# A change to a kernel

A Trainium2 kernel in Tile for eight cores. Each change is traced through the code before it is run; then its result is given, and at the end why.

## The inputs

From the reference program:

~~~python
kernel_name = 'mk_adj_resnorm_d4_adj_r2_f84c0d'
~~~

The reference program's inputs, by name, type and shape, before any split over the cores:

~~~text
x: bfloat16 [4096, 128]
adj: bfloat16 [4096, 4096]
L0_gnn_w_global: bfloat16 [1]
L0_gnn_w_local: bfloat16 [4096]
L0_gnn_W_agg: bfloat16 [128, 128]
L1_gnn_H_v: bfloat16 [128, 1]
L2_gnn_W1: bfloat16 [128, 16]
L2_gnn_W2: bfloat16 [16, 128, 128]
L2_gnn_b: bfloat16 [16, 128]
L3_gnn_W: bfloat16 [128, 128]
L3_gnn_b: bfloat16 [128]
~~~

## The kernel

This version passes the check below. Lines that stand in the diff are not repeated here, as marked.

~~~python
import concourse.bass as bass
from concourse import mybir
from concourse.masks import make_identity
AF = mybir.ActivationFunctionType
OP = mybir.AluOpType
AX = mybir.AxisListType
ET = mybir.EngineType
BF = mybir.dt.bfloat16
F32 = mybir.dt.float32
U16 = mybir.dt.uint16
# ... lines 11 to 19 stand in the diff
def kernel(tc, ins, outs):
    nc = tc.nc
    pid = nc.sync.partition_id()
    with tc.sbuf_pool(name="const", bufs=1) as cp, tc.sbuf_pool(name="work", bufs=1) as wk, \
            tc.psum_pool(name="psum", bufs=1) as pp:
        with tc.manual_schedule():
            body(tc, nc, pid, ins, outs, cp, wk, pp)
def body(tc, nc, pid, ins, outs, cp, wk, pp):
    x, adj, out = ins["x"], ins["adj"], outs[0]
    act, dve, pool, pe, sp = nc.scalar, nc.vector, nc.gpsimd, nc.tensor, nc.sync
    A = cp.tile([128, 8, 4, 512], BF, name="A")
    AT = cp.tile([128, 32, 512], BF, name="AT")
    MK = cp.tile([128, 2, 32, 256], BF, name="MK")
    ZE = cp.tile([128, 2, 32, 256], BF, name="ZE")
    xs = cp.tile([128, 16, 2, 128], BF, name="xs")
    xo = cp.tile([128, 4, 128], BF, name="xo")
    sc_all = cp.tile([128, 8, 4], F32, name="sc_all")
    x1_all = cp.tile([128, 2, 8, 2, 129], BF, name="x1_all")
    z_all = cp.tile([128, 2, 8, 2, 129], BF, name="z_all")
    def as_rows(t):
        return t[:].rearrange("p h r q f -> p (h r q f)")[:, 0:4096].rearrange(
            "p (h r q f) -> p h r q f", h=2, r=8, q=2)
    x3_all, o_all = as_rows(x1_all), as_rows(z_all)
# ... lines 43 to 51 stand in the diff
    b2 = cp.tile([16, 128], BF, name="b2")
    w3 = cp.tile([128, 128], BF, name="w3")
    hb = cp.tile([128, 128], BF, name="hb")
# ... lines 55 to 75 stand in the diff
    load_x(8, 12)
    load_a(4)
    load_x(12, 16)
    sp.dma_start(out=xo[:].rearrange("p (h q) f -> p h q f", h=2),
                 in_=x[bass.ds(pid * 512, 512), :].rearrange("(h p q) f -> p h q f", h=2, q=2))
    load_a(5)
    sp.dma_start(out=wagg[:], in_=ins["L0_gnn_W_agg"][:, :])
    sp.dma_start(out=hb[:], in_=ins["L1_gnn_H_v"][:, :].rearrange("f o -> (o f)").partition_broadcast(128))
    load_a(6)
    load_a(7)
    sp.dma_start(out=w3[:], in_=ins["L3_gnn_W"][:, :])
    sp.dma_start(out=w1[:], in_=ins["L2_gnn_W1"][:, :])
    sp.dma_start(out=b2[:], in_=ins["L2_gnn_b"][:, :])
    sp.dma_start(out=b3[:], in_=ins["L3_gnn_b"][:].partition_broadcast(128))
    sp.dma_start(out=w2[:], in_=ins["L2_gnn_W2"].rearrange("k c f -> c k f"))
    idb = cp.tile([128, 128], BF, name="idb")
# ... lines 92 to 110 stand in the diff
        sems = iter(cc.sems)
        def send(dst, src, pat=GATHER):
            sem = next(sems)
            inc = cc.remote_dma_broadcast_einops(dst, src, remote_sem=sem, repeat=pat)
            return lambda: cc.wait_inc(sem, inc, acquire=[dst])
        sg = wk.tile([128, 5], F32, name="sg")
        s = wk.tile([128, 4], F32, name="s")
        s2 = wk.tile([128, 4], F32, name="s2")
        hc = wk.tile([128, 128], F32, name="hc")
        hm = wk.tile([128, 1], F32, name="hm")
# ... lines 121 to 129 stand in the diff
            for q in range(2):
                for b in range(4):
                    pe.transpose(p[:, q, b, :], A[:, u // 2, b, 256 * (u % 2) + q:256 * (u % 2) + 256:2], idb[:])
            dst = AT[:, 2 * u:2 * u + 2, :].rearrange("p k (b i) -> p k b i", b=4)
            if u < 15:
                act.copy(dst, p[:])
            else:
                act.copy(dst[:, 0], p[:, 0])
                dve.tensor_copy(dst[:, 1], p[:, 1])
        def layer0(u):
            for q in range(2):
# ... lines 141 to 166 stand in the diff
            if u >= 2:
# ... lines 168 to 182 stand in the diff
                dve.tensor_scalar(hc[:], hb[:], hm[:, 0:1], None, OP.subtract)
                for b in range(4):
                    pool.tensor_scalar(base[:, b], xo[:, b], s2[:, b:b + 1], 0.0, OP.mult, OP.add)
        layer0(14)
        layer0(15)
        pa = [bank(1 + h, [128, 2, 128], F32, f"pa{h}") for h in range(2)]
        for h in range(2):
            cols = slice(256 * h, 256 * h + 256)
            dve.tensor_tensor(gb[:, cols], g[:, cols], sB[:, cols], OP.mult)
            for q in range(2):
                b = 2 * h + q
                pe.matmul(pa[h][:, q], lhsT=gb[:, b * 128:(b + 1) * 128], rhs=wagg[:],
                          start=(q == 0), stop=True, skip_group_check=True)
        for h in range(2):
            dve.scalar_tensor_tensor(y[:, 2 * h:2 * h + 2], pa[h][:], 0.0, base[:, 2 * h:2 * h + 2], OP.max, OP.add)
        def ln_stats(y, bs, name):
            n = len(bs)
            st = wk.tile([128, n, 6], F32, name=name + "st")
            mv = wk.tile([128, n, 2], F32, name=name + "mv")
            rs = wk.tile([128, n], F32, name=name + "rs")
            nm = wk.tile([128, n], F32, name=name + "nm")
            for i, b in enumerate(bs):
                dve.bn_stats(st[:, i], y[:, b])
            for i in range(n):
                dve.bn_aggr(mv[:, i], st[:, i])
            return mv, rs, nm
        def ln_rstd(mv, rs):
            act.activation(rs[:], mv[:, :, 1], AF.Ln, bias=epst[:, 0:1])
            act.activation(rs[:], rs[:], AF.Exp, scale=-0.5)
        def ln_shift(mv, rs, nm):
            dve.scalar_tensor_tensor(nm[:], mv[:, :, 0], -1.0, rs[:], OP.mult, OP.mult)
        def ln_apply(dst, y, bs, rs, nm, engines):
            for i, b in enumerate(bs):
                e = engines[i]
                if e == "a":
                    act.activation(dst(b), y[:, b], AF.Identity, scale=rs[:, i:i + 1], bias=nm[:, i:i + 1])
                else:
                    eng = dve if e == "v" else pool
# ... lines 221 to 248 stand in the diff
        x3f = x1f
        ob = wk.tile([128, 4, 128], BF, name="ob")
        y2 = wk.tile([128, 4, 128], F32, name="y2")
        y3 = y4 = y2
        rec = wk.tile([128, 4], F32, name="rec")
        nT = wk.tile([16, 512], BF, name="nT")
        x2T = wk.tile([128, 512], BF, name="x2T")
# ... lines 256 to 318 stand in the diff
                mrow = fb.tile([128, 4], F32, name="mrow")
                dgt = fb.tile([128, 128], F32, name="dgt")
                rm = fb.tile([128, 4], F32, name="rm")
                ef = fb.tile([128, 4, 128], BF, name="ef")
                eT = fb.tile([128, 4, 128], BF, name="eT")
                xs32 = xs[:].rearrange("p u q f -> p (u q f)").bitcast(F32)
                acc = xs32[:, 0:516].rearrange("p (b f) -> p b f", b=4)
                zf = xs32[:, 516:1028].rearrange("p (b f) -> p b f", b=4)
                pen = xs32[:, 1028:1540].rearrange("p (b f) -> p b f", b=4)
                sP = bank(4, [128, 128], F32, "sP")
                tP = bank(5, [128, 4, 128], BF, "tP")
                oP = [bank(6 + h, [128, 2, 256], F32, f"oP{h}") for h in range(2)]
                A6 = A[:].rearrange("p r b (h c q) -> p r b h c q", h=2, q=2)
                def true_logits(r, b):
                    dve.tensor_scalar(dgt[:], idf[:], sc_all[:, bass.ds(r, 1), b], None, OP.mult)
                    pe.matmul(sP[:], lhsT=ones[:], rhs=dgt[:], start=True, stop=True)
                    a = A6[:, bass.ds(r, 1), :, b // 2, :, b % 2].rearrange("p r b c -> p (r b) c")
                    dve.tensor_scalar(pen, a, 0.0, -3e38, OP.is_equal, OP.mult)
                    for i in range(4):
                        dve.tensor_tensor(zf[:, i], a[:, i], sP[:], OP.mult)
                    dve.tensor_tensor(zf, zf, pen, OP.add)
                dve.memset(mrow[:], -1e38)
                dve.memset(acc, 0.0)
                with tc.For_i(0, 8, 1) as r:
                    for b in range(4):
                        true_logits(r, b)
                        dve.tensor_reduce(rm[:], zf, AX.X, OP.max)
                        dve.tensor_tensor(mrow[:], mrow[:], rm[:], OP.max)
                dve.tensor_scalar(mrow[:], mrow[:], -1.0, None, OP.mult)
                with tc.For_i(0, 8, 1) as r:
                    for b in range(4):
                        true_logits(r, b)
                        for i in range(4):
                            act.activation(ef[:, i], zf[:, i], AF.Exp, bias=mrow[:, i:i + 1])
                            pe.transpose(tP[:, i], ef[:, i], idb[:])
                        dve.tensor_copy(eT[:], tP[:])
                        xv = x1_all[:, b // 2, bass.ds(r, 1), b % 2, :].rearrange("p r f -> p (r f)")
                        for i in range(4):
                            pe.matmul(oP[i // 2][:, i % 2, 0:129], lhsT=eT[:, i], rhs=xv,
                                      start=(i % 2 == 0), stop=True, skip_group_check=True)
                        for h in range(2):
                            dve.tensor_tensor(acc[:, 2 * h:2 * h + 2], acc[:, 2 * h:2 * h + 2], oP[h][:, :, 0:129], OP.add)
# ... lines 361 to 496 stand in the diff
        w_x3 = []
        for h in range(2):
            bs = (2 * h, 2 * h + 1)
            dve.scalar_tensor_tensor(y3[:, 2 * h:2 * h + 2], acc2[h][:, :, 0:128], 0.0,
                                     x2f[:, 2 * h:2 * h + 2], OP.max, OP.add)
            mv, rs, nm = ln_stats(y3, bs, f"l2{h}")
            ln_rstd(mv, rs)
            ln_shift(mv, rs, nm)
            ln_apply(lambda b: x3b[:, b], y3, bs, rs, nm, "va")
            w_x3.append(send(x3_all[:, h], x3b[:, 2 * h:2 * h + 2]))
            dve.tensor_copy(rsum[:, 2 * h:2 * h + 2], acc2[h][:, :, 128])
            ln_apply(lambda b: x3f[:, b], y3, bs, rs, nm, "pp")
        for w in w_x3:
            w()
        for b in ball:
            dve.scalar_tensor_tensor(base3[:, b], b3[:], rsum[:, b:b + 1], x3f[:, b], OP.mult, OP.add)
        g3 = [bank(4 + h, [128, 256], F32, f"g3{h}") for h in range(2)]
        def spmm3(jh, ih):
            for r in range(8):
                for qj in range(2):
                    t = 4 * r + 2 * jh + qj
                    pe.matmul(g3[ih][:], lhsT=x3_all[:, jh, r, qj, :], rhs=AT[:, t, 256 * ih:256 * ih + 256],
                              start=(jh == 0 and r == 0 and qj == 0), stop=(jh == 1 and r == 7 and qj == 1))
        spmm3(0, 0)
        spmm3(0, 1)
        spmm3(1, 0)
        outr = out.rearrange("(r h p q) f -> h p r q f", r=8, h=2, q=2)
        w_o = []
        for h in range(2):
            bs = (2 * h, 2 * h + 1)
            cols = slice(256 * h, 256 * h + 256)
            dve.tensor_copy(yb[:, cols], g3[h][:])
            if h == 0:
                spmm3(1, 1)
            p4 = bank(6 + h, [128, 2, 128], F32, f"p4{h}")
            for q in range(2):
                b = 2 * h + q
                pe.matmul(p4[:, q], lhsT=yb[:, b * 128:(b + 1) * 128], rhs=w3T[:],
                          start=(q == 0), stop=True, skip_group_check=True)
            dve.tensor_tensor(y4[:, 2 * h:2 * h + 2], p4[:], base3[:, 2 * h:2 * h + 2], OP.add)
            mv, rs, nm = ln_stats(y4, bs, f"l3{h}")
            ln_rstd(mv, rs)
            ln_shift(mv, rs, nm)
            ln_apply(lambda b: ob[:, b], y4, bs, rs, nm, "va")
            w_o.append(send(o_all[:, h], ob[:, 2 * h:2 * h + 2]))
        for h in range(2):
            w_o[h]()
            sp.dma_start(out=outr[h], in_=o_all[:, h])
~~~

## The check

Each version is built for the chip and then run in the instruction-level simulator with its race detector on. The run must end, and the outputs must be finite and agree with the reference within bounds. A version can fail by a data race, a semaphore race, a deadlock, NaN or inf, wrong values, a read of memory that it has not written, or a refusal by the build. The simulator fills memory that was never written with NaN and refuses most reads of bytes that still belong to an earlier tile. Tile gives a tile its slot at its first write; tiles of one tag take their slots in the order in which the code first writes them, while other ready work may be reordered; a deadlock over slots is found when the kernel is built. The race detector takes semaphore waits and drains, with what follows from them, as order. Queue order serves between TensorE's matmuls and transposes, except in the row-tile case below; on another engine it does not order a compute instruction's write after an earlier compute instruction's read, whatever the distance. It also counts as data races, when nothing orders them, two engines on one PSUM bank and 32-partition quadrant, reads included; two matmuls from different row tiles of one tiling mode into one bank and quadrant; and two Pool instructions in which different Q7 cores both read or both write the same 16 partitions, the cores being counted from each operand's start partition. A wait on an engine's compute instruction covers its earlier compute instructions. Most reads of SBUF or PSUM bytes last written under another tensor's name are refused, padding included.

## Change 1, to the kernel above

~~~diff
--- before.py
+++ after.py
@@ -11,9 +11,10 @@
 I32 = mybir.dt.int32
 EPS = 1e-5
 RING = ("core_a", "core_b", "hbm")
-SAFE_LOGIT = 6.0
-MUL, SUB = (3, 4, 5), (0, 1, 2, 6, 7)
-POOL_SLOTS = (7, 10, 11, 15, 18, 19, 22, 23, 26, 27, 30, 31)
+SUM_LO, SUM_HI = 0.007, 8000.0
+POOL_MUL = ((0, 1, 2), (0, 1, 2))
+DVE_MUL = ((), (3, 4))
+SPLIT_Z = (6, 7)
 GATHER = "R p q f -> S p R q f"
 def input_shard_spec():
     return {"adj": (RING, None), "L0_gnn_w_local": (RING,)}
@@ -43,9 +44,7 @@
     scr = ZE[:, 1].rearrange("p t i -> p (t i)")
     scf32 = scr.bitcast(F32)
     base = scf32[:, 0:512].rearrange("p (b f) -> p b f", b=4)
-    dg = scf32[:, 512:1024].rearrange("p (b f) -> p b f", b=4)
-    sB = scf32[:, 1024:1536]
-    mx = scr[:, 4096:6144].bitcast(U16)
+    sB = scf32[:, 512:1024]
     wagg = cp.tile([128, 128], BF, name="wagg")
     w1 = cp.tile([128, 16], BF, name="w1")
     w2 = cp.tile([128, 16, 128], BF, name="w2")
@@ -55,21 +54,27 @@
     b3 = cp.tile([128, 128], BF, name="b3")
     wl = cp.tile([128, 4], BF, name="wl")
     wg = cp.tile([128, 1], BF, name="wg")
+    wlB = cp.tile([128, 512], BF, name="wlB")
     def bank(i, shape, dt, name):
         return pp.tile(shape, dt, name=name, tag=f"b{i}")
+    act.preload_act_table_set("natural_log_exp_and_others")
     xr = x.rearrange("(u p q) f -> p u q f", u=16, q=2)
     ar = adj.rearrange("(h p q) j -> p h q j", h=2, q=2)
-    def load_a(r):
+    def load_a(r, c0=0, c1=512):
         for h in range(2):
-            sp.dma_start(out=A[:, r, 2 * h:2 * h + 2], in_=ar[:, h, :, 512 * r:512 * r + 512])
+            eng = act if h and r == 0 else sp
+            eng.dma_start(out=A[:, r, 2 * h:2 * h + 2, c0:c1], in_=ar[:, h, :, 512 * r + c0:512 * r + c1])
     def load_x(u0, u1):
         sp.dma_start(out=xs[:, u0:u1], in_=xr[:, u0:u1])
-    load_a(0)
+    load_a(0, 0, 256)
+    load_a(0, 256, 512)
+    load_x(0, 2)
     load_a(1)
-    load_x(0, 4)
+    load_x(2, 4)
     sp.dma_start(out=wl[:].rearrange("p (h q) -> p h q", h=2),
                  in_=ins["L0_gnn_w_local"].rearrange("(h p q) -> p h q", h=2, q=2))
     sp.dma_start(out=wg[:], in_=ins["L0_gnn_w_global"][:].partition_broadcast(128))
+    sp.dma_start(out=wlB[:], in_=ins["L0_gnn_w_local"][:].partition_broadcast(128))
     load_a(2)
     load_x(4, 8)
     load_a(3)
@@ -92,19 +97,17 @@
     idf = cp.tile([128, 128], F32, name="idf")
     ones = cp.tile([128, 128], F32, name="ones")
     epst = cp.tile([128, 1], F32, name="epst")
-    okv = cp.tile([128, 1], F32, name="okv")
     x1b = wk.tile([128, 4, 129], BF, name="x1b")
     zb = wk.tile([128, 4, 129], BF, name="zb")
     dve.memset(ZE[:, 0, 0:2], 0.0)
     dve.memset(ones[:], 1.0)
     dve.memset(epst[:], EPS)
-    dve.memset(okv[:], 1.0)
     make_identity(nc, idb[:])
     make_identity(nc, idf[:])
     pool.memset(x1b[:, :, 128:129], 1.0)
     pool.memset(zb[:, :, 128:129], 1.0)
     warm = bank(1, [128, 512], F32, "warm")
-    for i in range(6):
+    for i in range(5):
         pe.matmul(warm[:], lhsT=ZE[:, 0, 0, 0:128], rhs=ZE[:, 0, 0:2, :].rearrange("p t i -> p (t i)"), start=True, stop=True)
     with tc.collective(replica_groups=[list(range(8))], sems=9,
                        shared_outs=[sc_all[:], x1_all[:], z_all[:]]) as cc:
@@ -121,9 +124,6 @@
         gb = wk.tile([128, 512], BF, name="gb")
         w3T = wk.tile([128, 128], BF, name="w3T")
         y = wk.tile([128, 4, 128], F32, name="y")
-        amf = wk.tile([128, 1], F32, name="amf")
-        mx1 = wk.tile([128, 1], U16, name="mx1")
-        AU = A[:].bitcast(U16)
         g = bank(0, [128, 512], F32, "g")
         def transposes(u):
             p = bank(4 + u % 4, [128, 2, 4, 128], BF, "tp")
@@ -141,26 +141,29 @@
                 pe.matmul(g[:], lhsT=xs[:, u, q, :], rhs=AT[:, 2 * u + q, :],
                           start=(u == 0 and q == 0), stop=(u == 15 and q == 1))
         def mask(r):
-            mk = MK[:, :, 4 * r:4 * r + 4].rearrange("p h t i -> p t h i")
-            at = AT[:, 4 * r:4 * r + 4].rearrange("p t (h i) -> p t h i", h=2)
-            if r in MUL:
-                dve.tensor_scalar(mk, at, 0.0, None, OP.not_equal)
+            for h in range(2):
+                mk, at = MK[:, h, 4 * r:4 * r + 4], AT[:, 4 * r:4 * r + 4, 256 * h:256 * h + 256]
+                if r in POOL_MUL[h] + DVE_MUL[h]:
+                    dve.tensor_scalar(mk, at, 0.0, None, OP.not_equal)
+                else:
+                    dve.tensor_scalar(mk, at, 0.0, -1.0, OP.is_equal, OP.mult)
+        def sigmoids(step):
+            if step == 0:
+                dve.tensor_scalar(sg[:, 0:4], wl[:], -1.0, 87.0, OP.mult, OP.min)
+                dve.tensor_scalar(sg[:, 4:5], wg[:], -1.0, 87.0, OP.mult, OP.min)
+                dve.tensor_scalar(sB.rearrange("p (h q i) -> p h q i", h=2, q=2),
+                                  wlB[:].rearrange("p (h i q) -> p h q i", h=2, q=2), -1.0, 87.0, OP.mult, OP.min)
+            elif step == 1:
+                act.activation(sg[:], sg[:], AF.Exp)
+                act.activation(sB, sB, AF.Exp)
             else:
-                dve.tensor_scalar(mk, at, 0.0, -1.0, OP.is_equal, OP.mult)
-        def fold(r):
-            rows = lambda r: AU[:, r].rearrange("p b j -> p (b j)")
-            dve.tensor_tensor(mx, rows(0) if r == 1 else mx, rows(r), OP.max)
-        def sigmoids():
-            dve.tensor_scalar(sg[:, 0:4], wl[:], -1.0, 87.0, OP.mult, OP.min)
-            dve.tensor_scalar(sg[:, 4:5], wg[:], -1.0, 87.0, OP.mult, OP.min)
-            act.activation(sg[:], sg[:], AF.Exp)
-            dve.tensor_scalar(sg[:], sg[:], 1.0, None, OP.add)
-            dve.reciprocal(sg[:], sg[:])
-            dve.tensor_scalar(s[:], sg[:, 0:4], sg[:, 4:5], None, OP.mult)
-            dve.tensor_scalar(s2[:], s[:], -1.0, 2.0, OP.mult, OP.add)
-            for b in range(4):
-                pool.tensor_scalar(dg[:, b], idf[:], s[:, b:b + 1], 0.0, OP.mult, OP.add)
-        ps = None
+                dve.tensor_scalar(sg[:], sg[:], 1.0, None, OP.add)
+                dve.reciprocal(sg[:], sg[:])
+                dve.tensor_scalar(s[:], sg[:, 0:4], sg[:, 4:5], None, OP.mult)
+                dve.tensor_scalar(s2[:], s[:], -1.0, 2.0, OP.mult, OP.add)
+                dve.tensor_scalar(sB, sB, 1.0, None, OP.add)
+                dve.reciprocal(sB, sB)
+                dve.tensor_scalar(sB, sB, sg[:, 4:5], None, OP.mult)
         for u in range(16):
             r = u // 2
             transposes(u)
@@ -168,15 +171,8 @@
                 layer0(u - 2)
             if u % 2 == 0 and r >= 1:
                 mask(r - 1)
-            if u % 2:
-                if r >= 1:
-                    fold(r)
-            if u == 5:
-                sigmoids()
-            if u == 9:
-                ps = bank(1, [128, 512], F32, "ps")
-                pe.matmul(ps[:], lhsT=ones[:], rhs=dg.rearrange("p b i -> p (b i)"), start=True, stop=True)
-                act.copy(sB, ps[:])
+            if u in (5, 7, 9):
+                sigmoids((u - 5) // 2)
             if u == 13:
                 dve.tensor_reduce(hm[:], hb[:], AX.X, OP.add)
                 dve.tensor_scalar(hm[:], hm[:], 1.0 / 128, None, OP.mult)
@@ -221,28 +217,26 @@
                     eng.tensor_scalar(dst(b), y[:, b], rs[:, i:i + 1], nm[:, i:i + 1], OP.mult, OP.add)
         x1f = wk.tile([128, 4, 128], F32, name="x1f")
         sco = wk.tile([128, 4], F32, name="sco")
-        junk = wk.tile([128, 128], F32, name="junk")
+        junk = wk.tile([128, 4, 128], BF, name="junk")
         sraw = wk.tile([128, 4], F32, name="sraw")
         ball = (0, 1, 2, 3)
         mv0, rs0, nm0 = ln_stats(y, ball, "l0")
         ln_rstd(mv0, rs0)
         for b in range(4):
-            dve.tensor_tensor_reduce(junk[:], y[:, b], hc[:], 1.0, 0.0, OP.mult, OP.add, sraw[:, b:b + 1])
+            dve.tensor_tensor_reduce(junk[:, b], y[:, b], hc[:], 1.0, 0.0, OP.mult, OP.add, sraw[:, b:b + 1])
         dve.tensor_tensor(sco[:], sraw[:], rs0[:], OP.mult)
         w_sc = send(sc_all[:], sco[:], "R p b -> S p R b")
         ln_shift(mv0, rs0, nm0)
         ln_apply(lambda b: x1b[:, b, 0:128], y, ball, rs0, nm0, "vava")
         w_x1 = [send(x1_all[:, h], x1b[:, 2 * h:2 * h + 2]) for h in range(2)]
-        mask(7)
+        for i, b in enumerate(ball):
+            pool.tensor_scalar(x1f[:, b], y[:, b], rs0[:, i:i + 1], nm0[:, i:i + 1], OP.mult, OP.add)
         w_sc()
         for w in w_x1:
             w()
         tw = bank(3, [128, 128], BF, "tw")
         pe.transpose(tw[:], w3[:], idb[:])
         act.copy(w3T[:], tw[:])
-        for w in (1024, 512, 256):
-            dve.tensor_tensor(mx[:, 0:w], mx[:, 0:w], mx[:, w:2 * w], OP.max)
-        dve.tensor_reduce(mx1[:], mx[:, 0:256], AX.X, OP.max)
         x2b = wk.tile([128, 4, 128], BF, name="x2b")
         x2f = wk.tile([128, 4, 128], F32, name="x2f")
         x3b = wk.tile([128, 4, 128], BF, name="x3b")
@@ -256,63 +250,145 @@
         yb = wk.tile([128, 512], BF, name="yb")
         base3 = wk.tile([128, 4, 128], F32, name="base3")
         rsum = wk.tile([128, 4], F32, name="rsum")
-        smx = wk.tile([128, 1], F32, name="smx")
-        bnd = wk.tile([1, 2], F32, name="bnd")
-        okf = wk.tile([1, 1], F32, name="okf")
+        okq = wk.tile([128, 2, 2], BF, name="okq")
         oki = wk.tile([1, 1], I32, name="oki")
+        u_sb = wk.tile([128, 2, 4, 256], BF, name="u_sb")
+        node = wk.tile([128, 2, 16], BF, name="node")
         scf = sc_all[:].rearrange("p r b -> p (r b)")
         num = [bank(h, [128, 2, 256], F32, f"num{h}") for h in range(2)]
         def logits(h, r):
-            cols = slice(256 * h, 256 * h + 256)
-            for b in range(4):
-                t = 4 * r + b
-                sc = scf[:, t:t + 1]
-                if t in POOL_SLOTS:
-                    pool.tensor_scalar(ZE[:, h, t], AT[:, t, cols], sc, 0.0, OP.mult, OP.add)
+            for t in range(4 * r, 4 * r + 4):
+                at = AT[:, t].rearrange("p (h i) -> p h i", h=2)
+                if r in SPLIT_Z:
+                    dve.tensor_scalar(ZE[:, h, t], at[:, h], scf[:, t:t + 1], 60.0, OP.mult, OP.min)
                 elif h == 0:
-                    dve.tensor_scalar(ZE[:, :, t], AT[:, t].rearrange("p (h i) -> p h i", h=2), sc, 60.0, OP.mult, OP.min)
+                    dve.tensor_scalar(ZE[:, :, t], at, scf[:, t:t + 1], 60.0, OP.mult, OP.min)
         def exps(h, r):
             ze = ZE[:, h, 4 * r:4 * r + 4]
             act.activation(ze, ze, AF.Exp)
-        def mul_mask(h, r):
+        def mul_mask(eng, h, r):
             ze = ZE[:, h, 4 * r:4 * r + 4]
-            dve.tensor_tensor(ze, ze, MK[:, h, 4 * r:4 * r + 4], OP.mult)
-        def attend(src, h, r):
-            for b in range(4):
+            eng.tensor_tensor(ze, ze, MK[:, h, 4 * r:4 * r + 4], OP.mult)
+        started = set()
+        def attend(src, h, rs_, stop=False):
+            for r in rs_:
+                for b in range(4):
+                    for q in range(2):
+                        pe.matmul(num[h][:, q, 0:129], lhsT=src[:, h, 4 * r + b, 128 * q:128 * q + 128],
+                                  rhs=x1_all[:, b // 2, r, b % 2, :],
+                                  start=(h not in started), stop=(stop and r == rs_[-1] and b == 3), skip_group_check=True)
+                        started.add(h)
+        def half(h):
+            return (2 * h, 2 * h + 1), slice(256 * h, 256 * h + 256)
+        ones_b = wk.tile([128, 1], BF, name="ones_b")
+        pool.memset(ones_b[:], 1.0)
+        def row_sums(h):
+            rc, sm = rec[:, 2 * h:2 * h + 2], num[h][:, :, 128]
+            dve.tensor_scalar(rc, sm, 1e-30, None, OP.max)
+            dve.reciprocal(rc, rc)
+            dve.tensor_scalar(okq[:, h], sm, SUM_LO, None, OP.is_ge)
+            dve.scalar_tensor_tensor(okq[:, h], sm, SUM_HI, okq[:, h], OP.is_le, OP.mult)
+        def count_ok(h):
+            for q in range(2):
+                pe.matmul(ck[:], lhsT=ones_b[:], rhs=okq[:, h, q:q + 1],
+                          start=(h == 0 and q == 0), stop=(h == 1 and q == 1), skip_group_check=True)
+        def residual1(h):
+            for q in range(2):
+                b = 2 * h + q
+                dve.scalar_tensor_tensor(y2[:, b], num[h][:, q, 0:128], rec[:, b:b + 1], x1f[:, b], OP.mult, OP.add)
+        def x2_t(h):
+            _, cols = half(h)
+            tp = bank(3, [128, 256], BF, "tp2")
+            for q in range(2):
+                pe.transpose(tp[:, q * 128:(q + 1) * 128], x2b[:, 2 * h + q], idb[:])
+            dve.tensor_copy(x2T[:, cols], tp[:])
+        def nodes(h):
+            _, cols = half(h)
+            nd = bank(3, [128, 2, 16], F32, "nd")
+            for q in range(2):
+                pe.matmul(nd[:, q], lhsT=x2T[:, 256 * h + 128 * q:256 * h + 128 * q + 128], rhs=w1[:],
+                          start=(q == 0), stop=True, skip_group_check=True)
+            dve.tensor_copy(node[:], nd[:])
+        spreads = {}
+        def spread(h, g):
+            nb = spreads[h, g] = bank(4 + g % 3, [128, 4, 256], BF, "nb")
+            for i in range(4):
                 for q in range(2):
-                        pe.matmul(num[h][:, q, 0:129], lhsT=src[:, h, 4 * r + b, 128 * q:128 * q + 128],
-                              rhs=x1_all[:, b // 2, r, b % 2, :],
-                              start=(src is MK and r == SUB[0] and b == 0 and q == 0),
-                              stop=(src is ZE and r == 7 and b == 3), skip_group_check=True)
-        for r in SUB:
-            attend(MK, 0, r)
+                    pe.transpose(nb[:, i, q * 128:(q + 1) * 128],
+                                 node[:, q, 4 * g + i:4 * g + i + 1].to_broadcast([128, 128]), idb[:])
+        def scale_x(h, g):
+            _, cols = half(h)
+            dve.tensor_tensor(u_sb[:, g % 2], spreads[h, g][:], x2T[:, cols].unsqueeze(1).to_broadcast([128, 4, 256]), OP.mult)
+        def contract(h, g, zp):
+            for i in range(4):
+                for q in range(2):
+                    pe.matmul(zp[:, q], lhsT=u_sb[:, g % 2, i, q * 128:(q + 1) * 128], rhs=w2[:, 4 * g + i],
+                              start=(g == 0 and i == 0 and q == 0), stop=(g == 3 and i == 3), skip_group_check=True)
+        def node_n(h):
+            _, cols = half(h)
+            np_ = bank(3, [16, 256], F32, "np")
+            pe.matmul(np_[:], lhsT=w1[:], rhs=x2T[:, cols], start=True, stop=True)
+            act.copy(nT[:, cols], np_[:])
+        for r in range(8):
+            if r >= 3:
+                attend(MK, 0, [r])
         for r in range(8):
             logits(0, r)
             exps(0, r)
-            if r == 1:
-                dve.tensor_scalar(amf[:], mx1[:], 32768.0, 1e30, OP.is_ge, OP.mult)
-                dve.tensor_tensor(amf[:], amf[:], mx1[:].bitcast(BF), OP.max)
-                dve.tensor_reduce(smx[:], scf, AX.X, OP.max, apply_absolute_value=True)
-                bp = bank(3, [1, 2, 128], F32, "bp")
-                pe.matmul(bp[:, 0], lhsT=amf[:], rhs=idf[:], start=True, stop=True, skip_group_check=True)
-                pe.matmul(bp[:, 1], lhsT=smx[:], rhs=idf[:], start=False, stop=True, skip_group_check=True)
-            if r == 3:
-                dve.tensor_reduce(bnd[:], bp[:], AX.X, OP.max)
-                dve.tensor_tensor(okf[:], bnd[:, 0:1], bnd[:, 1:2], OP.mult)
-                dve.tensor_scalar(oki[:], okf[:], SAFE_LOGIT, None, OP.is_le)
-            if r in (0, 1, 2):
-                attend(ZE, 0, r)
-            if r == 6:
-                mul_mask(0, 3)
-                attend(ZE, 0, 3)
-            if r == 7:
-                mul_mask(0, 4)
-                attend(ZE, 0, 4)
-                mul_mask(0, 5)
-                for j in (6, 5, 7):
-                    attend(ZE, 0, j)
-        for i, b in enumerate(ball):
-            pool.tensor_scalar(x1f[:, b], y[:, b], rs0[:, i:i + 1], nm0[:, i:i + 1], OP.mult, OP.add)
+        for r in POOL_MUL[0]:
+            mul_mask(pool, 0, r)
+        attend(ZE, 0, [3, 0, 4, 5, 1, 6, 2, 7], stop=True)
+        ck = bank(2, [1, 1], F32, "ck")
+        row_sums(0)
+        count_ok(0)
+        residual1(0)
+        mv, rs, nm = ln_stats(y2, (0, 1), "l10")
+        attend(MK, 1, [5, 6, 7])
+        for r in (0, 1, 2):
+            logits(1, r)
+            exps(1, r)
+        ln_rstd(mv, rs)
+        ln_shift(mv, rs, nm)
+        ln_apply(lambda b: x2b[:, b], y2, (0, 1), rs, nm, "vv")
+        for r in (3, 4, 5, 6, 7):
+            logits(1, r)
+            exps(1, r)
+        for r in POOL_MUL[1]:
+            mul_mask(pool, 1, r)
+        ln_apply(lambda b: x2f[:, b], y2, (0, 1), rs, nm, "pp")
+        x2_t(0)
+        attend(ZE, 1, [0])
+        nodes(0)
+        mul_mask(dve, 1, 3)
+        attend(ZE, 1, [3])
+        spread(0, 0)
+        spread(0, 1)
+        mul_mask(dve, 1, 4)
+        attend(ZE, 1, [1, 4])
+        scale_x(0, 0)
+        spread(0, 2)
+        spread(0, 3)
+        scale_x(0, 1)
+        attend(ZE, 1, [5])
+        zp0 = bank(7, [128, 2, 128], F32, "zp0")
+        contract(0, 0, zp0)
+        attend(ZE, 1, [6, 2, 7], stop=True)
+        row_sums(1)
+        count_ok(1)
+        residual1(1)
+        mv1, rs1, nm1 = ln_stats(y2, (2, 3), "l11")
+        dve.tensor_scalar(oki[:], ck[:], 511.5, None, OP.is_ge)
+        ln_rstd(mv1, rs1)
+        contract(0, 1, zp0)
+        scale_x(0, 2)
+        ln_shift(mv1, rs1, nm1)
+        ln_apply(lambda b: x2b[:, b], y2, (2, 3), rs1, nm1, "va")
+        scale_x(0, 3)
+        contract(0, 2, zp0)
+        contract(0, 3, zp0)
+        node_n(0)
+        dve.tensor_copy(zb[:, 0:2, 0:128], zp0[:])
+        ln_apply(lambda b: x2f[:, b], y2, (2, 3), rs1, nm1, "pp")
         ok = nc.values_load(oki[0:1, 0:1], engines=[ET.PE, ET.Activation, ET.DVE, ET.Pool, ET.SP], min_val=0, max_val=1)
         with tc.If(ok < 1):
             with tc.sbuf_pool(name="fb", bufs=1) as fb:
@@ -361,136 +437,58 @@
                 dve.tensor_scalar(mrow[:], acc[:, :, 128], 1e-30, None, OP.max)
                 dve.reciprocal(mrow[:], mrow[:])
                 for i in range(4):
-                    dve.scalar_tensor_tensor(x1f[:, i], acc[:, i, 0:128], mrow[:, i:i + 1], x1f[:, i], OP.mult, OP.add)
-                dve.memset(okv[:], 0.0)
-                dve.memset(num[0][:], 0.0)
-                dve.memset(sc_all[:], 0.0)
-                dve.memset(ZE[:], 0.0)
-        with tc.sbuf_pool(name="up", bufs=4) as up:
-            def tail1_stats(h):
-                bs = (2 * h, 2 * h + 1)
-                rc = rec[:, 2 * h:2 * h + 2]
-                dve.tensor_scalar(rc, num[h][:, :, 128], 1e-30, None, OP.max)
-                dve.reciprocal(rc, rc)
-                dve.tensor_scalar(rc, rc, okv[:, 0:1], None, OP.mult)
-                for q in range(2):
-                    b = 2 * h + q
-                    dve.scalar_tensor_tensor(y2[:, b], num[h][:, q, 0:128], rec[:, b:b + 1], x1f[:, b], OP.mult, OP.add)
-                return ln_stats(y2, bs, f"l1{h}")
-            def node_t(h):
-                cols = slice(256 * h, 256 * h + 256)
-                tp = bank(3, [128, 256], BF, "tp2")
-                for q in range(2):
-                    pe.transpose(tp[:, q * 128:(q + 1) * 128], x2b[:, 2 * h + q], idb[:])
-                dve.tensor_copy(x2T[:, cols], tp[:])
-            nbs, us = {}, {}
-            def spread(h, kp):
-                nb = nbs[h, kp] = bank(4 + kp % 3, [128, 2, 256], F32, "nb")
-                for i in range(2):
-                    k = 2 * kp + i
-                    pe.matmul(nb[:, i], lhsT=w1[:, k:k + 1].to_broadcast([128, 128]), rhs=x2T[:, 256 * h:256 * h + 256],
-                              start=(i == 0), stop=True, skip_group_check=True)
-            def scale_x(h, kp, via_act):
-                u = us[h, kp] = up.tile([128, 2, 256], BF, name="u")
-                xb = x2T[:, 256 * h:256 * h + 256].unsqueeze(1).to_broadcast([128, 2, 256])
-                src = nbs[h, kp]
-                if via_act:
-                    v = up.tile([128, 2, 256], BF, name="v")
-                    act.copy(v[:], src[:])
-                    src = v
-                dve.tensor_tensor(u[:], src[:], xb, OP.mult)
-            def contract(h, kp, zp):
-                u = us[h, kp]
-                for i in range(2):
+                    dve.scalar_tensor_tensor(y2[:, i], acc[:, i, 0:128], mrow[:, i:i + 1], x1f[:, i], OP.mult, OP.add)
+                mvf, rsf, nmf = ln_stats(y2, ball, "fb")
+                ln_rstd(mvf, rsf)
+                ln_shift(mvf, rsf, nmf)
+                ln_apply(lambda b: x2b[:, b], y2, ball, rsf, nmf, "vvvv")
+                ln_apply(lambda b: x2f[:, b], y2, ball, rsf, nmf, "vvvv")
+                x2_t(0)
+                nodes(0)
+                zpf = bank(7, [128, 2, 128], F32, "zpf")
+                for g in range(4):
+                    spread(0, g)
+                    scale_x(0, g)
+                    contract(0, g, zpf)
+                node_n(0)
+                dve.tensor_copy(zb[:, 0:2, 0:128], zpf[:])
+        wz0 = send(z_all[:, 0], zb[:, 0:2])
+        x2_t(1)
+        nodes(1)
+        zp1 = bank(2, [128, 2, 128], F32, "zp1")
+        acc2 = [bank(h, [128, 2, 256], F32, f"acc{h}") for h in range(2)]
+        def node_bias(h):
+            for q in range(2):
+                b = 2 * h + q
+                pe.matmul(acc2[h][:, q, 0:128], lhsT=nT[:, b * 128:(b + 1) * 128], rhs=b2[:],
+                          start=(q == 0), stop=False, skip_group_check=True)
+        def spmm2(jh, ih, rs_):
+            for r in rs_:
+                for qj in range(2):
+                    t = 4 * r + 2 * jh + qj
                     for q in range(2):
-                        pe.matmul(zp[:, q], lhsT=u[:, i, q * 128:(q + 1) * 128], rhs=w2[:, 2 * kp + i],
-                                  start=(kp == 0 and i == 0 and q == 0), stop=(kp == 7 and i == 1), skip_group_check=True)
-            def node_n(h):
-                cols = slice(256 * h, 256 * h + 256)
-                np_ = bank(3, [16, 256], F32, "np")
-                pe.matmul(np_[:], lhsT=w1[:], rhs=x2T[:, cols], start=True, stop=True)
-                return lambda: dve.tensor_copy(nT[:, cols], np_[:])
-            mv, rs, nm = tail1_stats(0)
-            bs = (0, 1)
-            for r in SUB:
-                attend(MK, 1, r)
-            for r in range(3):
-                logits(1, r)
-                exps(1, r)
-                attend(ZE, 1, r)
-            ln_rstd(mv, rs)
-            ln_shift(mv, rs, nm)
-            ln_apply(lambda b: x2b[:, b], y2, bs, rs, nm, "vv")
-            node_t(0)
-            zp0 = bank(7, [128, 2, 128], F32, "zp0")
-            for r in range(3, 8):
-                logits(1, r)
-                exps(1, r)
-            ln_apply(lambda b: x2f[:, b], y2, bs, rs, nm, "pp")
-            for kp in range(8):
-                spread(0, kp)
-                scale_x(0, kp, kp >= 6)
-                if kp == 1:
-                    mul_mask(1, 3)
-                    attend(ZE, 1, 3)
-                if kp == 3:
-                    mul_mask(1, 4)
-                    attend(ZE, 1, 4)
-                if kp == 5:
-                    mul_mask(1, 5)
-                    attend(ZE, 1, 5)
-                    attend(ZE, 1, 6)
-                if kp == 7:
-                    attend(ZE, 1, 7)
-                if kp >= 2:
-                    contract(0, kp - 2, zp0)
-            contract(0, 6, zp0)
-            contract(0, 7, zp0)
-            fin = node_n(0)
-            dve.tensor_copy(zb[:, 0:2, 0:128], zp0[:])
-            wz0 = send(z_all[:, 0], zb[:, 0:2])
-            fin()
-            wz0()
-            mv, rs, nm = tail1_stats(1)
-            bs = (2, 3)
-            ln_rstd(mv, rs)
-            ln_shift(mv, rs, nm)
-            ln_apply(lambda b: x2b[:, b], y2, bs, rs, nm, "va")
-            ln_apply(lambda b: x2f[:, b], y2, bs, rs, nm, "pp")
-            node_t(1)
-            zp1 = bank(2, [128, 2, 128], F32, "zp1")
-            acc2 = [bank(h, [128, 2, 256], F32, f"acc{h}") for h in range(2)]
-            def node_bias(h):
-                for q in range(2):
-                    b = 2 * h + q
-                    pe.matmul(acc2[h][:, q, 0:128], lhsT=nT[:, b * 128:(b + 1) * 128], rhs=b2[:],
-                              start=(q == 0), stop=False, skip_group_check=True)
-            def spmm2(jh, ih, rs_):
-                for r in rs_:
-                    for qj in range(2):
-                        t = 4 * r + 2 * jh + qj
-                        for q in range(2):
-                            b = 2 * ih + q
-                            pe.matmul(acc2[ih][:, q, 0:129], lhsT=AT[:, t, b * 128:(b + 1) * 128],
-                                      rhs=z_all[:, jh, r, qj, :], start=False,
-                                      stop=(jh == 1 and r == 7 and qj == 1), skip_group_check=True)
-            for kp in range(8):
-                spread(1, kp)
-                scale_x(1, kp, kp % 3 != 2)
-                if kp == 1:
-                    node_bias(0)
-                if kp >= 2:
-                    spmm2(0, 0, (kp - 2,))
-                    contract(1, kp - 2, zp1)
-            contract(1, 6, zp1)
-            contract(1, 7, zp1)
-            fin = node_n(1)
-            dve.tensor_copy(zb[:, 2:4, 0:128], zp1[:])
-            wz1 = send(z_all[:, 1], zb[:, 2:4])
-            fin()
-            wz1()
-        spmm2(0, 0, (6, 7))
+                        b = 2 * ih + q
+                        pe.matmul(acc2[ih][:, q, 0:129], lhsT=AT[:, t, b * 128:(b + 1) * 128],
+                                  rhs=z_all[:, jh, r, qj, :], start=False,
+                                  stop=(jh == 1 and r == 7 and qj == 1), skip_group_check=True)
+        wz0()
+        for g in range(4):
+            spread(1, g)
+            if g >= 2:
+                scale_x(1, g - 2)
+        scale_x(1, 2)
+        scale_x(1, 3)
+        contract(1, 0, zp1)
+        contract(1, 1, zp1)
+        node_n(1)
+        contract(1, 2, zp1)
+        contract(1, 3, zp1)
+        dve.tensor_copy(zb[:, 2:4, 0:128], zp1[:])
+        wz1 = send(z_all[:, 1], zb[:, 2:4])
+        wz1()
+        node_bias(0)
         node_bias(1)
+        spmm2(0, 0, range(8))
         spmm2(0, 1, range(8))
         spmm2(1, 0, range(8))
         spmm2(1, 1, range(8))
~~~

### Trace

1. The hunks, in the diff's order.
- Constants: `SAFE_LOGIT`, `MUL`, `SUB`, `POOL_SLOTS` go. `POOL_MUL`, `DVE_MUL`, `SPLIT_Z`, `SUM_LO`, `SUM_HI` come.
- `scr` views: `dg` and `mx` go, and `sB` moves to `scf32[:, 512:1024]`.
- Loads: `wlB` [128, 512] is added, the table set is preloaded, `load_a` takes columns and one of its DMAs issues from act.
- `okv` goes, and the warm loop has 5 trips.
- `amf`, `mx1`, `AU`, `fold` go. `mask` is rewritten per half and `sigmoids` takes steps.
- The `u` loop: the `fold` call and the `ps` matmul are dropped.
- After layer 0: `junk` is bf16, `mask(7)` is removed, `x1f` is computed earlier on Pool, and the maximum folding goes.
- Attention: new `okq`, `ck` (bank 2), `u_sb`, `node`, and new `attend`, `spread`, `scale_x`, `contract` orders.
- Fallback: it now redoes the layer-1 norm and the layer-2 node work for half 0.
- Tail: the `up` pool is gone, and half 1 uses `u_sb` with two slots.

2. `sB` and `base`. `scr` is `ZE[:, 1]`, so `base` is fp32 0..511 (bf16 0..1023, t 0..3) and `sB` is fp32 512..1023 (t 4..7). Step 0 of `sigmoids` writes all 512 columns of `sB` at u = 5 from `wlB`, step 1 exponentiates at u = 7, and step 2 finishes at u = 9. The rearrange `"p (h i q) -> p h q i"` gives block b = 2h+q, index i, which matches the `gb` columns. `logits(0, r)` later overwrites t 0..7 through the same tile `ZE`, after `gb` and `y` are issued, so Tile's tracking orders the two. This closes.

3. Loads. `load_a(0, 0, 256)` and `load_a(0, 256, 512)` cover r = 0 in columns 0..511 for both h, with h = 1 issued from act. `load_x(0, 2)`, `load_x(2, 4)`, `load_x(4, 8)` and the rest cover all 16. No gap is found. The Trainium skill's DMA page lists ACT as an HWDGE issuer, so the new issuing engine is legal.

4. The masks. `MK` is written only inside `mask(r)`: `mk, at = MK[:, h, 4 * r:4 * r + 4], ...`, followed by one `dve.tensor_scalar` into `mk`. The only call left in the loop is `if u % 2 == 0 and r >= 1: mask(r - 1)`, with `r = u // 2`.
- u = 0: r = 0, no call.
- u = 2: r = 1, `mask(0)`, slots t 0..3.
- u = 8: r = 4, `mask(3)`, slots 12..15.
- u = 14: r = 7, `mask(6)`, slots 24..27.
- u = 15: odd, no call.

So the loop writes t 0..27 for both h. Slots t 28..31 were written by `mask(7)` after `ln_apply`, and the diff has `-        mask(7)` with the `x1f` loop in its place.

5. Is there another writer of `MK[:, :, 28:32]`? The omitted ranges all stand in the diff, so none is hidden. After the loop come `layer0(14)`, `layer0(15)`, `pa`, the norm, the sends, and then the attention. `mul_mask` only reads `MK`, and the fallback does not write it. No memset of `MK` exists; the initial memset is of `ZE[:, 0, 0:2]`. There is no other writer.

6. Who reads those slots? `for r in range(8): if r >= 3: attend(MK, 0, [r])` reaches r = 7. There `lhsT=src[:, h, 4 * r + b, 128 * q:128 * q + 128]` reads `MK[:, 0, 28..31, :]`. Later `attend(MK, 1, [5, 6, 7])` reads `MK[:, 1, 28..31, :]`. Neither depends on data. `MK` is a const-pool tile with one slot, so these bytes were never written by anything. The simulator holds NaN there, and the matmul with `x1_all` takes them as its stationary operand. The first such read is for h = 0, r = 7, b = 0, q = 0, before any half-1 work.

7. Does a conditional skip the read? `attend(MK, 0, [r])` stands before `ok` is loaded, so it runs on every core. The read is certain.

8. PSUM in the attention. `started` makes `start` true only for the first matmul on each `num[h]`: r = 3, b = 0, q = 0 for h = 0, and r = 5 for h = 1. By the PSUM page of the Trainium skill, one clear covers the 2 KiB bank, and later matmuls overwrite or add where appropriate. The q halves use disjoint columns 0..128 and 256..384, so this closes. `ck` sits alone in bank 2 and takes one start over four matmuls before `oki` reads it.

9. `u_sb` for half 0. `scale_x(0, 0)` and `scale_x(0, 1)` fill slots 0 and 1. `contract(0, 0, zp0)` and `contract(0, 1, zp0)` are each issued before `scale_x(0, 2)` and `scale_x(0, 3)` refill their slots. This half is in order.

10. `u_sb` for half 1. The loop gives spread 0, 1, 2, `scale_x(1, 0)`, spread 3, `scale_x(1, 1)`. Then come `scale_x(1, 2)` and `scale_x(1, 3)`, and only after them `contract(1, 0, zp1)`. With `g % 2`, group 2 overwrites slot 0 and group 3 overwrites slot 1 before groups 0 and 1 are contracted. `contract(1, 0)` therefore multiplies group 2's data by `w2[:, 0..3]`, and `contract(1, 1)` does the same with group 3's. The values for half 1 of z are wrong. This is a second fault, met much later.

11. `nb` banks. `bank(4 + g % 3)` puts g = 0 and g = 3 in bank 4. In both halves `scale_x(h, 0)` precedes `spread(h, 3)` in the code, so the release is reachable. [128, 4, 256] bf16 is 2048 bytes, one bank. Each transpose writes an even, unit-step run of 128 bf16 on a word boundary, which the PSUM page allows. No fault here.

12. Engine legality. Pool's new work (`mul_mask(pool, ...)`, `x1f`, `x2f`, `ones_b`) touches SBUF only. `scale_x` has one PSUM input (`nb`) and one SBUF input. `residual1` reads PSUM once per instruction. `junk` in bf16 is only the elementwise output, while the sum goes to the fp32 `sraw`. Nothing here is plainly refused.

13. Weighing. Two faults are found. The unwritten `MK[:, :, 28:32]` is read on every schedule, at the opening of the attention. The overwritten `u_sb` slots give finite wrong values in layer 2, far later. The first is met first; it could be reported through the NaN it carries, but its nature is a read of memory that nothing wrote. The forecast is a failure by an unwritten read, with NaN as the nearest alternative name.

Verdict before the run: it reads memory that it has not written, or goes out of bounds (chance of passing: 2 in 100).

### Result

The version read memory that it had not written, or went out of bounds.

~~~text
concourse.bass_interp.WorkerFailure: Worker process crashed during simulation: 1 (exit code 1), 2 (exit code 1), 3 (exit code 1), 4 (exit code 1), 5 (exit code 1), 8 (exit code 1)
Worker 1 raised RuntimeError: Attempt to read data for sbuf tensor MK_109 (id: 8) accessed memory that's uninitialized
(The other workers' errors are in this exception's `raised`, and on stderr.)
~~~

## Trying a fix

Steps 4 to 7 found it: the uninitialized bytes of `MK_109` fit slots 28 to 31, left without `mask(7)` by the change; it must return before the attention. Step 10's slip, half 1 refilling both `u_sb` slots before contracting them, needs each contraction before its refill.

~~~diff
--- before.py
+++ after.py
@@ -230,4 +230,5 @@
         ln_apply(lambda b: x1b[:, b, 0:128], y, ball, rs0, nm0, "vava")
         w_x1 = [send(x1_all[:, h], x1b[:, 2 * h:2 * h + 2]) for h in range(2)]
+        mask(7)
         for i, b in enumerate(ball):
             pool.tensor_scalar(x1f[:, b], y[:, b], rs0[:, i:i + 1], nm0[:, i:i + 1], OP.mult, OP.add)
@@ -477,8 +478,8 @@
             if g >= 2:
                 scale_x(1, g - 2)
+        contract(1, 0, zp1)
         scale_x(1, 2)
+        contract(1, 1, zp1)
         scale_x(1, 3)
-        contract(1, 0, zp1)
-        contract(1, 1, zp1)
         node_n(1)
         contract(1, 2, zp1)
~~~

`mask(7)` fills slots 28 to 31 of both halves after `AT` is complete, so every `MK` read has a writer. Groups 0 and 1 of half 1 are contracted before groups 2 and 3 take their slots. Neither edit adds a tile or a semaphore. `scale_x(1, 0)` still precedes `spread(1, 3)` in bank 4. What remains is a fault behind the first one, in the rewritten fallback or in the bf16 rounding of `node`. A pass is likely. Chance of passing: 82 in 100.

The patched version passed the check.

The pass confirms that both edits together satisfy the check; no run tested the `u_sb` reorder alone, so step 10's fault is argued from the code, and the patched version was not run on a chip. The patch cures the unwritten read: row 7 gets its real mask values. It gives up the change's removal of `mask(7)`, and the half-1 order in which `scale_x(1, 2)` and `scale_x(1, 3)` precede the first contraction. Raising `u_sb` to four slots, indexed by `g`, would by the code also mend that order.

## Why change 1 failed

The rule comes from the stated check: bytes never written may as a rule not be read as an operand of a matmul. Before the change, the separate `mask(7)` after the layer-0 norm supplied the row that the loop, one row behind, does not reach. A chip would be harmed: the matmul would use whatever SBUF held as the row-7 mask term, so the sums would be wrong (not run). For `u_sb` the rule is that a slot's last use must stand in the code before its refill.

The trace in hindsight. The forecast was right. Step 4 decided it by counting the `mask` calls; steps 5 to 7 hold too. The result settles the choice between the unwritten read and NaN: the simulator refused the read itself. The second fault, step 10's two-slot `u_sb` in the half-1 order, was not reached by the failing run and showed in no message. Step 12's "Nothing here is plainly refused" agrees with the build getting as far as simulation.

To carry over. When a change replaces a block near a loop that handles rows one behind, list the rows the loop's calls cover and find who writes the last one before its first read. When a buffer is indexed modulo its slots, check in each caller's order that every use precedes the refill.
